# A change to a kernel

A Trainium2 kernel in raw Bass. Each change is traced through the code before it is run; then its result is given, and at the end why.

## The inputs

The reference program's inputs, by name, type and shape:

~~~text
x: float32 [8, 512, 512]
ctx_1024: float32 [8, 512, 512]
g_xattn: float32 [1]
g_ffn: float32 [1]
L0_xattn_Wq: float32 [512, 512]
L0_xattn_bq: float32 [512]
L0_xattn_Wk: float32 [512, 512]
L0_xattn_bk: float32 [512]
L0_xattn_Wv: float32 [512, 512]
L0_xattn_bv: float32 [512]
L0_xattn_Wo: float32 [512, 512]
L0_xattn_bo: float32 [512]
L0_xattn_w1: float32 [64, 3]
L0_xattn_b1: float32 [64]
L0_xattn_w2: float32 [64, 64]
L0_xattn_b2: float32 [64]
L0_xattn_w3: float32 [1, 64]
L0_xattn_b3: float32 [1]
L0_ffn_w1: float32 [2048, 512]
L0_ffn_w2: float32 [512, 2048]
~~~

## The kernel

This version passes the check below. Parts that the changes do not touch are left out, as marked.

~~~python
import math
from contextlib import ExitStack
import concourse.bass as bass
from concourse import mybir
F32 = mybir.dt.float32
F16 = mybir.dt.float16
F8 = mybir.dt.float8e4
ALU = mybir.AluOpType
ACT = mybir.ActivationFunctionType
AX = mybir.AxisListType
P = 128
B, S, D = 8, 512, 512
H, DK = 16, 32
HID = 2048
DH = 64
T = S // P
C = D // P
KC = HID // P
NB = HID // S
G4 = P // DK
EPS = 1e-5
WSCALE = 64.0
QSCALE = 1.0 / math.sqrt(DK)
LOG_T_MIN, LOG_T_MAX = math.log(0.1), math.log(10.0)
SHIFT = 3 * DK
MAGIC = float(3 * 2 ** 22 + 0x6600)
OFFSET = 1536.0
SETS = C * T
A_SETS = 40
A_DENSE = (2,) * (C + T) + (1,) * (T + C)
assert A_SETS + sum(A_DENSE) == H * T
LINKS_NORM, LINKS_W, LINKS_M, LINKS_F = 5 * C, 6, 11, 5 * T
SETUP_STEPS = G4 + 2 + 8
class Turn:
    def __init__(self, step, first):
        self.step, self.first = step, first
    def __add__(self, n):
        return Turn(self.step, self.first + n)
    def __sub__(self, n):
        return Turn(self.step, self.first - n)
    def __mul__(self, n):
        return Turn(self.step * n, self.first * n)
class Waits:
    def __init__(self, eng, stood):
        self.eng, self.stood, self.multiples, self.turn = eng, stood, {}, None
        self.value = eng.alloc_register("wait_value")
    def start_turn(self, turn):
        self.turn, self.fresh = turn, set()
    def wait_ge(self, semaphore, value):
        if not isinstance(value, Turn):
            self.eng.wait_ge(semaphore, value)
            return
        if value.step not in self.fresh:
            if value.step not in self.multiples:
                self.multiples[value.step] = self.eng.alloc_register(f"turn_times_{value.step}")
            self.eng.reg_mul(self.multiples[value.step], self.turn, value.step)
            self.fresh.add(value.step)
        self.eng.reg_add(self.value, self.multiples[value.step], value.first)
        self.eng.wait_ge(semaphore, self.value)
    def stand(self):
        if self.turn is not None and self.fresh:
            self.eng.sem_inc(self.stood, 1)
def bank_uses(has_s, has_p, has_b, has_a):
    def some(stage, count, present=True):
        return [(stage, k) for k in range(count)] if present else []
    uses = some("S", 2, has_s) + some("K", C, has_p) + some("V", T, has_p) + some("W", T, has_b)
    uses += some("X", T, has_p) + some("Q", C, has_p)[:2] + some("xq", T, has_b) + some("Q", C, has_p)[2:]
    if has_b:
        uses += some("up0", NB)
    uses += some("M", 2, has_a)
    if has_b:
        uses += some("up1", NB)
    if has_a:
        uses += [("M", 2)]
    for t in range(T):
        if has_b:
            uses += some(f"turn{t}", 2)
            if t > 0:
                uses += [(f"down{t - 1}", 0)]
            if t + 2 < T:
                uses += some(f"up{t + 2}", NB)
        if has_a and t == 0:
            uses += [("M", 3)]
    uses += some(f"down{T - 1}", 1, has_b)
    return {use: n for n, use in enumerate(uses)}
USES = {-1: bank_uses(False, True, False, False), 0: bank_uses(True, True, False, True),
        1: bank_uses(False, True, True, True), 7: bank_uses(False, False, True, True),
        8: bank_uses(False, False, True, False)}
USES_ALL = len(USES[1])
MM = 4
assert USES_ALL % MM == 0
UNUSED = -(len(USES[-1]) + len(USES[0])) % MM
STARTS = {-1: UNUSED, 0: UNUSED + len(USES[-1]), 1: UNUSED + len(USES[-1]) + len(USES[0])}
STARTS[7] = STARTS[1] + 6 * USES_ALL
STARTS[8] = STARTS[7] + len(USES[7])
def mm_use(i, stage, k=0):
    if isinstance(i, int) and not 1 <= i <= 6:
        n = STARTS[i] + USES[i][stage, k]
        return n % MM, n // MM
    n = STARTS[1] + USES[1][stage, k]
    return n % MM, (i - 1) * (USES_ALL // MM) + n // MM
def nth(b, per, k):
    return (b + 1) * per + k
class Chain:
    def __init__(self, waits, sem, per, b):
        self.waits, self.sem, self.per, self.base, self.n = waits, sem, per, nth(b, per, 0), 0
    def link(self, instruction):
        instruction.then_inc(self.sem, 1)
        self.n += 1
        self.waits.wait_ge(self.sem, self.base + self.n)
    def end(self):
        assert self.n == self.per, (self.n, self.per)
def iterations(eng, waits, body):
    body(-1, 1)
    body(0, 0)
    with eng.Fori(0, 3) as turn:
        waits.start_turn(turn)
        body(Turn(2, 1), 1)
        body(Turn(2, 2), 0)
    waits.turn = None
    body(7, 1)
    body(8, 0)
def stages(i):
    if isinstance(i, int):
        return 0 <= i < B, 1 <= i <= B, i + 1 < B
    return True, True, True
def flamingo_kernel(nc, x, ctxT, g_xattn, g_ffn, WqT, bq, WkT, bk, WvT, bv, WoT, bo,
                    w1T, b1, w2T, b2, w3T, b3, f1T, f2T, out):
    with ExitStack() as ctx:
        def sb(name, shape, dt=F32):
            return ctx.enter_context(nc.sbuf_tensor(name, shape, dt))
        def sem(name):
            return ctx.enter_context(nc.semaphore(name))
# ... lines 134 to 153 left out
        part_pos = region3[:, 0, :]
        part_neg = region3[:, 1, :]
# ... lines 156 to 178 left out
        w2s = sb("w2s", [DH, DH])
# ... lines 180 to 193 left out
        zinv = sb("zinv", [P, S // DK])
# ... lines 195 to 200 left out
        hid1 = sb("hid1", [DH, H])
        hid2 = sb("hid2", [DH, H])
# ... lines 203 to 215 left out
        def bank(name):
            return ctx.enter_context(nc.psum_tensor(name, [P, S], F32))
# ... lines 218 to 221 left out
        mm_ps = mm_own + b_ps
        oz_ps = [mm_own, [o_ps, z_ps]]
# ... lines 224 to 233 left out
        mm_full = [sem(f"mm_full{n}") for n in range(MM)]
        mm_free = [sem(f"mm_free{n}") for n in range(MM)]
        per = {}
        def per_batch(name, events):
            s = sem(name)
            per[name] = (s, events)
            return s
# ... lines 241 to 246 left out
        set_used = per_batch("set_used", SETS)
        o_norm = per_batch("o_norm", C)
        y_sum = per_batch("y_sum", C)
        y_hi = per_batch("y_hi", C)
        y_done = per_batch("y_done", C)
# ... lines 252 to 276 left out
        def slot_of(n):
            return (n % G4) * C + n // G4
        def dense_tiles(point):
            first = A_SETS + sum(A_DENSE[:point])
            return range(first, first + A_DENSE[point])
        def set_tiles(s):
            first = A_SETS * s // SETS
            return {g: first + g for g in range(A_SETS * (s + 1) // SETS - first)}
# ... lines 285 to 288 left out
            def at(b):
                return b if isinstance(b, int) else sp_waits.turn * b.step + b.first
            def load_x(b):
                if isinstance(b, int) and b == 1:
                    sp_waits.wait_ge(f_tern, 8)
                elif not (isinstance(b, int) and b == 0):
                    sp_waits.wait_ge(set_used, nth(b - 2, SETS, SETS))
                sp.dma_start(xin[:, :, :], x[at(b)].rearrange("(t p) d -> p t d", p=P)).then_inc(x_in, 16)
            def load_c(b, c):
                sp_waits.wait_ge(c_done, nth(b, C, c - 1))
                sp.dma_start(cin[:, c % 2, :], ctxT[at(b), c * P:(c + 1) * P, :]) \
                    .then_inc(c_in[c % 2], 16)
            def load_res(b):
                sp_waits.wait_ge(out_done, (b + 1) * 16 * T)
                sp.dma_start(xres[:, :, :], x[at(b)].rearrange("(t p) d -> p t d", p=P)).then_inc(res_in, 16)
            def stack(b, par):
                for stage, dst, s_in, first in ((stage_k, kst[par], kst_in, 0), (stage_q, qst[par], qst_in, C)):
                    sp_waits.wait_ge(qk_lo_done, nth(b, 2 * C, first + C))
                    for slot, part in enumerate((0, 0, 1) if first == 0 else (0, 1, 0)):
                        for g in range(G4):
                            sp.dma_start(dst[slot * DK:(slot + 1) * DK, g * C:(g + 1) * C, :],
                                         stage[g * DK:(g + 1) * DK, part, :, :]).then_inc(s_in, 16)
# ... lines 311 to 353 left out
            def load_w(n, wT):
                sp.dma_start(w_from[n].rearrange("p (c n) -> p c n", c=C),
                             wT.rearrange("(c p) n -> p c n", p=P)).then_inc(w_in[n], 16)
# ... lines 357 to 380 left out
        SMALL_LOADS = 12 * 16
        @block.gpsimd
        def _(pool):
# ... lines 384 to 400 left out
            def split_c(b, c):
                pool_waits.wait_ge(c_in[c % 2], b * (16 * C // 2) + 16 * (c // 2 + 1))
                pool_waits.stand()
                pool.tensor_copy(c_hi[:, c, :], cin[:, c % 2, :]).then_inc(c_half, 1)
                pool_waits.wait_ge(c_half, nth(b, C, c + 1))
                pool.tensor_tensor(c_lo[:, c, :], cin[:, c % 2, :], c_hi[:, c, :], ALU.subtract).then_inc(c_done, 1)
            def split_y(b, G):
                pool_waits.wait_ge(o_norm, nth(b, C, G + 1))
                pool.tensor_tensor(part_pos, part_pos, part_neg, ALU.add).then_inc(y_sum, 1)
                pool_waits.wait_ge(y_sum, nth(b, C, G + 1))
                pool_waits.stand()
                pool.tensor_copy(yT[:, 0, G, :], part_pos).then_inc(y_hi, 1)
                pool_waits.wait_ge(y_hi, nth(b, C, G + 1))
                pool.tensor_tensor(yT[:, 1, G, :], part_pos, yT[:, 0, G, :], ALU.subtract).then_inc(y_done, 1)
            def inverse_deviation(b, mv, mv_done, with_eps, rstd, done):
                pool_waits.wait_ge(mv_done, nth(b, 1, 1))
                pool_waits.stand()
                pool.tensor_scalar(rstd[:, :], mv[:, :, 1], EPS, None, ALU.add).then_inc(with_eps, 1)
                pool_waits.wait_ge(with_eps, nth(b, 1, 1))
                pool.tensor_tensor(rstd[:, :], rstd[:, :], neg_half[:, :], ALU.pow).then_inc(done, 1)
            def body(i, par):
# ... lines 422 to 428 left out
                    ins.then_inc(res_ready, 1)
                for s in range(SETS):
                    if has_b and s % T == 1 and s > 1:
                        split_y(i - 1, s // T - 1)
                    if has_p and s % T == 0:
                        split_c(i + 1, s // T)
                if has_b:
                    split_y(i - 1, C - 1)
                def split_qk(n):
                    pool_waits.wait_ge(qk_hi_done, nth(i + 1, 2 * C, n + 1))
                    stage = stage_k if n < C else stage_q
                    pool.tensor_tensor(stage[:, 1, n % C, :], qk32[:, n % 2, :], stage[:, 0, n % C, :],
                                       ALU.subtract).then_inc(qk_lo_done, 1)
                def split_x(t):
                    pool_waits.wait_ge(x_hi_done, nth(i + 1, T, t + 1))
                    pool.tensor_tensor(x_split[t][:, 1, :], xin[:, t, :], x_split[t][:, 0, :], ALU.subtract) \
                        .then_inc(x_lo_done, 1)
                if has_p:
                    for n in range(C):
                        split_qk(n)
                    inverse_deviation(i + 1, mv1, mv1_done, var1_eps, rstd1, rstd1_done)
                    for t in range(T):
                        split_x(t)
                if has_b:
                    inverse_deviation(i - 1, mv2, mv2_done, var2_eps, rstd2, rstd2_done)
                if has_p:
# ... lines 455 to 466 left out
        def _(act):
            act_waits = Waits(act, stood)
            def weight_hi(n, name):
                act_waits.wait_ge(w_in[name], 16)
                nc.scalar.activation(w_hi[name][:, :, :].rearrange("p c n -> p (c n)"), w_from[name],
                                     ACT.Copy, scale=WSCALE).then_inc(w_hi_done, 1)
# ... lines 473 to 478 left out
            def first_exp(b, k):
                n, t = k // T, k % T
                act_waits.wait_ge(a_max, nth(b, H * T, k + 1))
                act_waits.wait_ge(a_stat, nth(b, H * T, k - 1))
                nc.scalar.activation(etile[:, k % 2, :], a_ps[k % 2][:, :], ACT.Exp,
                                     bias=nmax[:, slot_of(n), t:t + 1], scale=1.0).then_inc(a_exp, 1)
            def second_exp(b, s, g):
                slot = slot_of(G4 * (s // T) + g)
                act_waits.wait_ge(b_full, nth(b, H * T, G4 * s + g + 1))
                if s == 0 and g == 0:
                    act_waits.wait_ge(inv2t_done, nth(b, 1, 1))
                if g == 0:
                    act_waits.wait_ge(set_used, nth(b, SETS, s - 1))
                nc.scalar.activation(probs[:, s % 2, g, :], b_ps[g % 2][:, :], ACT.Exp,
                                     scale=inv2t[:, slot:slot + 1]).then_inc(b_exp, 1)
            def body(i, par):
# ... lines 495 to 505 left out
                def tiles_a(point):
                    for k in dense_tiles(point) if has_a else ():
                        first_exp(i, k)
                def qk_out(n, stage):
                    kq = 1 if n < C else 0
                    bank_n, before = mm_use(i, stage, n % C)
                    act_waits.wait_ge(mm_full[bank_n], before + 1)
                    if n >= 2:
                        act_waits.wait_ge(qk_lo_done, nth(i + 1, 2 * C, n - 1))
                    nc.scalar.activation(qk32[:, n % 2, :], mm_ps[bank_n][:, :], ACT.Identity,
                                         bias=bqk[:, kq, n % C:n % C + 1],
                                         scale=(1.0 if kq else QSCALE) / WSCALE,
                                         accum_out=qksum[1 - par][:, kq * C + n % C:kq * C + n % C + 1]) \
                        .then_inc(mm_free[bank_n], 1)
# ... lines 520 to 541 left out
                for n in range(C):
# ... lines 543 to 545 left out
                    for t in range(1, T, 2) if has_b and n == 1 else ():
                        bank_n, before = mm_use(i, "xq", t)
                        act_waits.wait_ge(mm_full[bank_n], before + 1)
                        nc.scalar.activation(xqT[:, :, t * P:(t + 1) * P], mm_16[bank_n][:, 0:C, :], ACT.Copy,
                                             bias=-OFFSET).then_inc(mm_free[bank_n], 1)
                def mlp(n, hid):
                    bank_n, before = mm_use(i, "M", n + 1)
                    act_waits.wait_ge(mm_full[bank_n], before + 1)
                    nc.scalar.activation(hid[:, :], mm_ps[bank_n][0:DH, 0:H], ACT.Gelu,
                                         bias=b12[:, n:n + 1]).then_inc(mm_free[bank_n], 1)
                def gelus(t):
                    if t >= 2:
                        act_waits.wait_ge(hq_done, nth(i - 1, T, t - 1))
                    if t == 1 and has_p:
                        act_waits.wait_ge(qst_in, (i + 2) * 16 * 3 * G4)
                    for n in range(NB):
                        bank_n, before = mm_use(i, f"up{t}", n)
                        act_waits.wait_ge(mm_full[bank_n], before + 1)
                        nc.scalar.activation(hbuf[t % 2][:, n * S:(n + 1) * S], mm_ps[bank_n][:, :],
                                             ACT.Gelu, scale=xmax[:, 3, t:t + 1]).then_inc(mm_free[bank_n], 1)
                def hidden_out(t):
                    if t == 0 and has_p:
                        act_waits.wait_ge(qk_lo_done, nth(i + 1, 2 * C, 2 * C))
                    if t == 1 and has_p:
                        act_waits.wait_ge(kst_in, (i + 2) * 16 * 3 * G4)
                    bank_n, before = mm_use(i, f"turn{t}", 0)
                    act_waits.wait_ge(mm_full[bank_n], before + 1)
                    nc.scalar.activation(hT[t % 2][:, 0:KC // 2, :], mm_16[bank_n], ACT.Copy, bias=-OFFSET) \
                        .then_inc(mm_free[bank_n], 1)
                if has_b:
                    gelus(0)
                if has_a:
                    bank_n, before = mm_use(i, "M", 0)
                    act_waits.wait_ge(mm_full[bank_n], before + 1)
                    nc.scalar.activation(mrow[:, :], mm_ps[bank_n][0:H * T, 0:P], ACT.Copy) \
                        .then_inc(mm_free[bank_n], 1)
                    mlp(0, hid1)
                if has_b:
                    gelus(1)
                if has_a:
                    mlp(1, hid2)
                if has_b:
                    for t in range(T):
                        hidden_out(t)
                        if t + 2 < T:
                            gelus(t + 2)
                if has_a:
                    act_waits.wait_ge(logt_done, nth(i, 1, 1))
                    nc.scalar.activation(expt[:, :], logt[:, :], ACT.Exp, scale=-1.0).then_inc(expt_done, 1)
            iterations(act, act_waits, body)
        @block.vector
        def _(dve):
            dve_waits = Waits(dve, stood)
            vec = nc.vector
            dve_waits.wait_ge(ident_in, 7)
            for g in range(G4):
                vec.memset(qmask[g * DK:(g + 1) * DK, g:g + 1], 1.0).then_inc(setup_dve, 1)
            for p in range(2):
                vec.memset(kst[p][SHIFT:SHIFT + 1, :, :], 1.0).then_inc(setup_dve, 1)
            def weight_lo(n, name):
                dve_waits.wait_ge(w_hi_done, n + 1)
                vec.scalar_tensor_tensor(out=w_lo[name][:, :, :].rearrange("p c n -> p (c n)"),
                                         in0=w_from[name], scalar=WSCALE,
                                         in1=w_hi[name][:, :, :].rearrange("p c n -> p (c n)"),
                                         op0=ALU.mult, op1=ALU.subtract).then_inc(w_lo_done, 1)
# ... lines 611 to 613 left out
            dve_waits.wait_ge(small_in, SMALL_LOADS)
            vec.tensor_scalar(bqk[:, 0, :], bqk[:, 0, :], QSCALE, None, ALU.mult).then_inc(setup_dve, 1)
            for f, factor in enumerate((1.0 / (S * S), -1.0 / S, 1.0 / (S * (S - 1.0) * (S / 2) ** 2))):
                vec.tensor_scalar(w1r[:, f, :], w1r[:, f, :], factor, None, ALU.mult).then_inc(setup_dve, 1)
            vec.tensor_scalar(w3s[:, :], ones32[0:DH, :], w3c[:, 0:1], None, ALU.mult).then_inc(setup_dve, 1)
            dve_waits.wait_ge(setup_tanh, 1)
            vec.tensor_scalar(bo_row[:, :], bo_row[:, :], tg[:, 0:1], None, ALU.mult).then_inc(setup_dve, 1)
            vec.tensor_scalar(tg_w[:, :], tg[:, 0:1], 1.0 / WSCALE, None, ALU.mult).then_inc(setup_dve, 1)
            vec.tensor_scalar(tg[:, 1:2], tg[:, 1:2], 1.0 / 127.0, None, ALU.mult).then_inc(setup_dve, 1)
            weight_lo(2, "q")
            weight_lo(3, "o")
            def row_max(b, k):
                dve_waits.wait_ge(a_full, nth(b, H * T, k + 1))
                vec.tensor_reduce(nmax[:, slot_of(k // T), k % T:k % T + 1], a_ps[k % 2][:, :], AX.X, ALU.max,
                                  negate=True).then_inc(a_max, 1)
            def row_stat(b, k):
                dve_waits.wait_ge(a_exp, nth(b, H * T, k + 1))
                vec.bn_stats(stat[:, slot_of(k // T) * T + k % T, :], etile[:, k % 2, :]).then_inc(a_stat, 1)
            def tile_a(b, k):
                row_max(b, k)
                if k > 0:
                    row_stat(b, k - 1)
            def normalise(b, G):
                c = Chain(dve_waits, norm_link, LINKS_NORM, b)
                c.n = 5 * G
                dve_waits.wait_ge(set_used, nth(b, SETS, T * (G + 1)))
                dve_waits.wait_ge(y_done, nth(b, C, G))
                c.link(vec.transpose(part_neg, oz_ps[G % 2][1][:, :]))
                c.link(vec.tensor_scalar(zinv[:, :], part_neg.rearrange("p (j c) -> p j c", c=DK)[:, :, 0],
                                         1e-30, None, ALU.max))
                c.link(vec.reciprocal(zinv[:, :], zinv[:, :]))
                c.link(vec.transpose(part_neg, zinv[:, :].unsqueeze(2).broadcast_to([P, S // DK, DK])))
                c.link(vec.scalar_tensor_tensor(out=part_pos, in0=oz_ps[G % 2][0][:, :], scalar=0.0, in1=part_neg,
                                                op0=ALU.max, op1=ALU.mult))
                vec.scalar_tensor_tensor(out=part_neg, in0=oz_ps[G % 2][0][:, :], scalar=0.0, in1=part_neg,
                                         op0=ALU.min, op1=ALU.mult).then_inc(o_norm, 1)
            def features(b, par):
                c = Chain(dve_waits, m_link, LINKS_M, b)
                dve_waits.wait_ge(a_stat, nth(b, H * T, H * T))
                total, diff, square, inv = (mstep[:, k, :] for k in range(4))
                c.link(vec.tensor_tensor(total, stat[:, :, 1], stat[:, :, 4], ALU.add))
                c.link(vec.tensor_tensor(diff, stat[:, :, 1], stat[:, :, 4], ALU.subtract))
                c.link(vec.tensor_tensor(diff, diff, diff, ALU.mult))
                c.link(vec.tensor_tensor(square, stat[:, :, 2], stat[:, :, 5], ALU.add))
                c.link(vec.scalar_tensor_tensor(out=square, in0=diff, scalar=S / 4.0, in1=square,
                                                op0=ALU.mult, op1=ALU.add))
                c.link(vec.tensor_tensor(total, total, total, ALU.mult))
                c.link(vec.reciprocal(inv, total))
                c.link(vec.tensor_tensor(square, square, inv, ALU.mult))
                c.link(vec.tensor_tensor(qkprod[:, :], qksum[par][:, 0:C], qksum[par][:, C:2 * C], ALU.mult))
                c.link(vec.tensor_tensor(feat[:, 0, :].rearrange("p (g c) -> p g c", g=G4),
                                         qkprod[:, :].unsqueeze(1).broadcast_to([P, G4, C]),
                                         qmask[:, :].unsqueeze(2).broadcast_to([P, G4, C]), ALU.mult))
                c.link(vec.tensor_reduce(feat[:, 1, :], nmax[:, :, :], AX.X, ALU.add))
                vec.tensor_reduce(feat[:, 2, :], square.rearrange("p (h t) -> p h t", t=T), AX.X, ALU.add) \
                    .then_inc(feat_done, 1)
                c.end()
            def residual(i, t):
                if t == 0:
                    dve_waits.wait_ge(res_ready, nth(i - 1, 1, 1))
                bank_n, before = mm_use(i, "W", t)
                dve_waits.wait_ge(mm_full[bank_n], before + 1)
                vec.scalar_tensor_tensor(out=xres[:, t, :], in0=mm_ps[bank_n][:, :], scalar=tg_w[:, 0:1],
                                         in1=xres[:, t, :], op0=ALU.mult, op1=ALU.add) \
                    .then_inc(mm_free[bank_n], 1)
            def residual_stat(i, t):
                bank_n, before = mm_use(i, "W", t)
                dve_waits.wait_ge(mm_free[bank_n], before + 1)
                return vec.bn_stats(st6[:, t, :], xres[:, t, :])
            def norm_residual(b, c, has_p):
                dve_waits.wait_ge(mv2_done, nth(b, 1, 1))
                dve_waits.wait_ge(rstd2_done, nth(b, 1, 1))
                if has_p:
                    dve_waits.wait_ge(x_lo_done, nth(b + 2, T, T))
                for t in range(T):
                    ins = vec.tensor_scalar(xq[:, t, :], xres[:, t, :], mv2[:, t, 0:1], rstd2[:, t:t + 1],
                                            ALU.subtract, ALU.mult)
                c.link(ins)
            def quantise_x(b, c):
                c.link(vec.tensor_reduce(xmax[:, 0, :], xq[:, :, :], AX.X, ALU.max, apply_absolute_value=True))
                c.link(vec.tensor_scalar(xmax[:, 0, :], xmax[:, 0, :], EPS, None, ALU.max))
                vec.tensor_scalar(xmax[:, 3, :], xmax[:, 0, :], s1_127[:, 0:1], None, ALU.mult)
                c.link(vec.reciprocal(xmax[:, 1, :], xmax[:, 0, :]))
                c.link(vec.tensor_scalar(xmax[:, 2, :], xmax[:, 1, :], 127.0, None, ALU.mult))
                for t in range(T):
                    vec.tensor_scalar(xq[:, t, :], xq[:, t, :], xmax[:, 2, t:t + 1], MAGIC,
                                      ALU.mult, ALU.add).then_inc(xq_done, 1)
                c.end()
            def norm_x(i, t, has_b):
                b = i + 1
                if t == 0 and has_b:
                    dve_waits.wait_ge(y_done, nth(i - 1, C, C))
                vec.tensor_scalar(x_split[t][:, 0, :], xin[:, t, :], mv1[:, t, 0:1], rstd1[:, t:t + 1],
                                  ALU.subtract, ALU.mult)
                vec.tensor_scalar(xin[:, t, :], xin[:, t, :], mv1[:, t, 0:1], rstd1[:, t:t + 1],
                                  ALU.subtract, ALU.mult).then_inc(x_hi_done, 1)
            def stat_x(b):
                dve_waits.wait_ge(x_in, (b + 1) * 16)
                for t in range(T):
                    ins = vec.bn_stats(st6[:, t, :], xin[:, t, :])
                ins.then_inc(p_link, 1)
                dve_waits.wait_ge(p_link, nth(b, 1, 1))
                dve_waits.stand()
                for t in range(T):
                    ins = vec.bn_aggr(mv1[:, t, :], st6[:, t, :])
                ins.then_inc(mv1_done, 1)
            def qk_hi(i, stage_name, n):
                bank_n, before = mm_use(i, stage_name, n)
                dve_waits.wait_ge(mm_free[bank_n], before + 1)
                stage = stage_q if stage_name == "Q" else stage_k
                vec.tensor_copy(stage[:, 0, n, :], qk32[:, n % 2, :]).then_inc(qk_hi_done, 1)
            def temperature(i):
                bank_n, before = mm_use(i, "M", 3)
                dve_waits.wait_ge(mm_full[bank_n], before + 1)
                vec.tensor_scalar(logt[:, :], mm_ps[bank_n][:, 0:H], b3s[:, 0:1], LOG_T_MAX,
                                  ALU.add, ALU.min).then_inc(mm_free[bank_n], 1)
                dve_waits.wait_ge(mm_free[bank_n], before + 1)
                vec.tensor_scalar(logt[:, :], logt[:, :], LOG_T_MIN, None, ALU.max).then_inc(logt_done, 1)
            def turned_xq(i):
                for t in range(0, T, 2):
                    bank_n, before = mm_use(i, "xq", t)
                    dve_waits.wait_ge(mm_full[bank_n], before + 1)
                    vec.tensor_scalar(xqT[:, :, t * P:(t + 1) * P], mm_16[bank_n][:, 0:C, :], OFFSET, None,
                                      ALU.subtract).then_inc(mm_free[bank_n], 1)
            def quantise_h(i, t):
                b = i - 1
                c = Chain(dve_waits, f_link, LINKS_F, b)
                c.n = 5 * t
                for n in range(NB):
                    bank_n, before = mm_use(i, f"up{t}", n)
                    dve_waits.wait_ge(mm_free[bank_n], before + 1)
                    ins = vec.tensor_reduce(hmax[:, n:n + 1], hbuf[t % 2][:, n * S:(n + 1) * S], AX.X, ALU.max,
                             apply_absolute_value=True)
                c.link(ins)
                c.link(vec.tensor_reduce(hsc[:, 0:1], hmax[:, :], AX.X, ALU.max))
                c.link(vec.tensor_scalar(hsc[:, 1:2], hsc[:, 0:1], EPS, None, ALU.max))
                vec.tensor_scalar(out_scale[:, t:t + 1], hsc[:, 1:2], s2_127[:, 0:1], None, ALU.mult)
                c.link(vec.reciprocal(hsc[:, 2:3], hsc[:, 1:2]))
                c.link(vec.tensor_scalar(hsc[:, 3:4], hsc[:, 2:3], 127.0, None, ALU.mult))
                vec.tensor_scalar(hq, hbuf[t % 2], hsc[:, 3:4], MAGIC, ALU.mult, ALU.add).then_inc(hq_done, 1)
            def turned_h(i, t):
                bank_n, before = mm_use(i, f"turn{t}", 1)
                dve_waits.wait_ge(mm_full[bank_n], before + 1)
                vec.tensor_scalar(hT[t % 2][:, KC // 2:KC, :], mm_16[bank_n], OFFSET, None, ALU.subtract) \
                    .then_inc(mm_free[bank_n], 1)
            def result(i, t):
                bank_n, before = mm_use(i, f"down{t}")
                dve_waits.wait_ge(mm_full[bank_n], before + 1)
                vec.scalar_tensor_tensor(out=xres[:, t, :], in0=mm_ps[bank_n][:, :], scalar=out_scale[:, t:t + 1],
                                         in1=xres[:, t, :], op0=ALU.mult, op1=ALU.add) \
                    .then_inc(mm_free[bank_n], 1)
            def ternary_scales():
                dve_waits.wait_ge(f_abs, 8)
                vec.tensor_reduce(wsum[:, :], wabs[:, :, :], AX.X, ALU.add).then_inc(f_sum, 1)
                for n in range(2):
                    bank_n, before = mm_use(0, "S", n)
                    dve_waits.wait_ge(mm_full[bank_n], before + 1)
                    vec.tensor_scalar(wmean[:, n:n + 1], mm_ps[bank_n][:, 0:1], 1.0 / (HID * D), EPS,
                                      ALU.mult, ALU.max).then_inc(mm_free[bank_n], 1)
                for n in range(2):
                    bank_n, before = mm_use(0, "S", n)
                    dve_waits.wait_ge(mm_free[bank_n], before + 1)
                vec.tensor_scalar(whalf[:, 0, :], wmean[:, :], -0.5, None, ALU.mult)
                vec.tensor_scalar(s1_127[:, :], wmean[:, 0:1], 1.0 / 127.0, None, ALU.mult)
                vec.tensor_scalar(s2_127[:, :], wmean[:, 1:2], tg[:, 1:2], None, ALU.mult)
                vec.tensor_scalar(whalf[:, 1, :], wmean[:, :], 0.5, None, ALU.mult).then_inc(f_sum, 1)
                dve_waits.wait_ge(f_sum, 2)
            def make_ternary(n):
                dve_waits.wait_ge(f_in[n % 2], 16 * (5 + n // 2))
                w, k = wstage[:, n % 2, :], n // 4
                dst = f1[:, n, :] if n < 4 else f2[:, 4 * (n - 4):4 * (n - 3), :].rearrange("p k n -> p (k n)")
                vec.tensor_scalar(dst, w, whalf[:, 0, k:k + 1], None, ALU.is_lt, saturate=False) \
                    .then_inc(f_sum, 1)
                dve_waits.wait_ge(f_sum, 3 + n)
                vec.scalar_tensor_tensor(out=dst, in0=w, scalar=whalf[:, 1, k:k + 1], in1=dst,
                                         op0=ALU.is_gt, op1=ALU.subtract, saturate=False).then_inc(f_tern, 1)
            def body(i, par):
                has_a, has_b, has_p = stages(i)
                for s in range(SETS):
                    for g in range(G4):
                        if has_a and g in set_tiles(s):
                            tile_a(i, set_tiles(s)[g])
                        if has_b and g == 0 and s % T == 1 and s > 1:
                            normalise(i - 1, s // T - 1)
                    if isinstance(i, int) and i == 0:
                        if s == 9:
                            ternary_scales()
                        if s >= 10:
                            make_ternary(s - 10)
                if isinstance(i, int) and i == 0:
                    make_ternary(6)
                    make_ternary(7)
                def tiles_a(point):
                    for k in dense_tiles(point) if has_a else ():
                        tile_a(i, k)
                for n in range(C):
                    tiles_a(n)
                    if has_p:
                        qk_hi(i, "K", n)
                    if has_b and n == 0:
                        normalise(i - 1, C - 1)
                if has_p:
                    stat_x(i + 1)
                for t in range(T):
                    tiles_a(C + t)
                    if has_p:
                        if t == 1:
# ... lines 821 to 834 left out
                if has_b:
                    c.link(residual_stat(i, T - 1))
                    dve_waits.stand()
                    for t in range(T):
                        ins = vec.bn_aggr(mv2[:, t, :], st6[:, t, :])
# ... lines 840 to 848 left out
                        turned_xq(i)
                if has_a:
                    row_stat(i, H * T - 1)
                if has_a:
                    features(i, par)
                if has_b:
                    quantise_h(i, 0)
                for t in range(T):
                    if has_b:
                        turned_h(i, t)
                        if t + 1 < T:
                            quantise_h(i, t + 1)
                        if t > 0:
                            result(i, t - 1)
                    if has_a and t == 0:
                        temperature(i)
                if has_b:
                    result(i, T - 1)
                if has_a:
                    dve_waits.wait_ge(expt_done, nth(i, 1, 1))
                    vec.tensor_scalar(inv2t[:, :], expt[:, :], 0.5 / QSCALE, None, ALU.mult) \
# ... lines 870 to 872 left out
        def _(pe):
            pe_waits = Waits(pe, stood)
            mat = nc.tensor.matmul
            def take(i, stage, k=0):
                bank_n, before = mm_use(i, stage, k)
                if not (isinstance(before, int) and before == 0):
                    pe_waits.wait_ge(mm_free[bank_n], before)
                return bank_n
            def drained(i, stage, k=0):
                bank_n, before = mm_use(i, stage, k)
                pe_waits.wait_ge(mm_free[bank_n], before + 1)
            def split_product(bank_n, left, right, tiles=()):
                tiles = list(tiles)
                if tiles:
                    tiles.pop(0)()
                pairs = [(c, l, r) for c in range(C) for l, r in ((0, 0), (0, 1), (1, 0))]
                for c, l, r in pairs:
                    if tiles and (c, l, r) == pairs[len(pairs) // 2]:
                        tiles.pop(0)()
                    ins = mat(mm_ps[bank_n][:, :], left[l](c), right[r](c),
                              start=(c, l, r) == pairs[0], stop=(c, l, r) == pairs[-1])
                ins.then_inc(mm_full[bank_n], 1)
            def rested(i, has_p, banks):
                for k in range(MM):
                    if mm_ps[mm_use(i, "K" if has_p else "W", k)[0]] in banks:
                        take(i, "K" if has_p else "W", k)
            def score_a(b, par, k):
                slot, t = slot_of(k // T), k % T
                pe_waits.wait_ge(a_exp, nth(b, H * T, k - 1))
                mat(a_ps[k % 2][:, :], qst[par][0:SHIFT, slot, t * P:(t + 1) * P], kst[par][0:SHIFT, slot, :],
                    start=True, stop=True).then_inc(a_full, 1)
            def score_b(b, par, s, g):
                slot, k = slot_of(G4 * (s // T) + g), s % T
                pe_waits.wait_ge(b_exp, nth(b, H * T, G4 * s + g - 1))
                mat(b_ps[g % 2][:, :], kst[par][0:SHIFT + 1, slot, k * P:(k + 1) * P],
                    qst[par][0:SHIFT + 1, slot, :], start=True, stop=True).then_inc(b_full, 1)
# ... lines 909 to 921 left out
            def denominators(s):
                G, k = s // T, s % T
                for g in range(G4):
                    ins = mat(oz_ps[G % 2][1][g * DK:(g + 1) * DK, :], ones32[:, 0:DK], probs[:, s % 2, g, :],
                              start=k == 0, stop=k == T - 1)
                ins.then_inc(set_used, 1)
            def body(i, par):
# ... lines 929 to 955 left out
                def tiles_a(point):
                    return [lambda k=k: score_a(i, par, k) for k in dense_tiles(point)] if has_a else []
                def alone(tiles):
                    for tile in tiles:
                        tile()
# ... lines 961 to 1004 left out
                for n in range(C):
# ... lines 1006 to 1011 left out
                    if has_b and n == 1:
                        for t in range(T):
# ... lines 1014 to 1016 left out
                            for c in range(C):
                                ins = nc.tensor.transpose(mm_16[bank_n][:, c, :], low[:, c * P:(c + 1) * P],
                                                          ident16[:, :])
                            ins.then_inc(mm_full[bank_n], 1)
                def up(t):
                    for n in range(NB):
                        bank_n = take(i, f"up{t}", n)
                        pe_waits.stand()
                        for c in range(C):
                            ins = mat(mm_ps[bank_n][:, :], xqT[:, c, t * P:(t + 1) * P],
                                      f1[:, c, n * S:(n + 1) * S], start=c == 0, stop=c == C - 1)
                        ins.then_inc(mm_full[bank_n], 1)
                def turn(t):
                    pe_waits.wait_ge(hq_done, nth(i - 1, T, t + 1))
                    low = hq.bitcast(F16).rearrange("p (n r) -> p r n", r=2)[:, 0, :]
                    for r in range(2):
                        bank_n = take(i, f"turn{t}", r)
                        for c in range(KC // 2):
                            k = r * (KC // 2) + c
                            ins = nc.tensor.transpose(mm_16[bank_n][:, c, :], low[:, k * P:(k + 1) * P],
                                                      ident16[:, :])
                        ins.then_inc(mm_full[bank_n], 1)
                def down(t):
                    drained(i, f"turn{t}", 0)
                    drained(i, f"turn{t}", 1)
                    bank_n = take(i, f"down{t}")
                    pe_waits.stand()
                    for k in range(KC):
                        ins = mat(mm_ps[bank_n][:, :], hT[t % 2][:, k, :], f2[:, k, :], start=k == 0, stop=k == KC - 1)
                    ins.then_inc(mm_full[bank_n], 1)
                if has_b:
                    for t in range(T):
                        drained(i, "xq", t)
                    up(0)
                if has_a:
                    if isinstance(i, int) and i == 0:
                        pe_waits.wait_ge(setup_dve, SETUP_STEPS)
                    pe_waits.wait_ge(feat_done, nth(i, 1, 1))
                    bank_n = take(i, "M", 0)
                    pe_waits.stand()
                    nc.tensor.transpose(mm_ps[bank_n][0:H * T, 0:P], nmax[:, :, :].rearrange("p h t -> p (h t)"),
                                        ident32[:, :]).then_inc(mm_full[bank_n], 1)
                    bank_n = take(i, "M", 1)
                    for f in range(3):
                        ins = mat(mm_ps[bank_n][0:DH, 0:H], w1r[:, f, :], feat[:, f, :], start=f == 0, stop=f == 2)
                    ins.then_inc(mm_full[bank_n], 1)
                if has_b:
                    up(1)
                if has_a:
                    drained(i, "M", 1)
                    bank_n = take(i, "M", 2)
                    pe_waits.stand()
                    mat(mm_ps[bank_n][0:DH, 0:H], w2s[:, :], hid1[:, :], start=True, stop=True) \
                        .then_inc(mm_full[bank_n], 1)
                for t in range(T):
                    if has_b:
                        turn(t)
                        if t > 0:
                            down(t - 1)
                        if t + 2 < T:
                            up(t + 2)
                    if has_a and t == 0:
                        drained(i, "M", 2)
                        bank_n = take(i, "M", 3)
                        mat(mm_ps[bank_n][:, 0:H], w3s[:, :], hid2[:, :], start=True, stop=True) \
                            .then_inc(mm_full[bank_n], 1)
                if has_b:
                    down(T - 1)
            iterations(pe, pe_waits, body)
def kernel(x, ctx_1024, g_xattn, g_ffn, L0_xattn_Wq, L0_xattn_bq, L0_xattn_Wk, L0_xattn_bk, L0_xattn_Wv,
           L0_xattn_bv, L0_xattn_Wo, L0_xattn_bo, L0_xattn_w1, L0_xattn_b1, L0_xattn_w2, L0_xattn_b2,
# ... lines 1088 to 1091 left out
    def transposed(a):
        return np.ascontiguousarray(np.swapaxes(np.asarray(a), -1, -2))
# ... lines 1094 to 1107 left out
    aps = {n: nc.dram_tensor(f"in_{n}_dram", a.shape, mybir.dt.from_np(a.dtype), kind="ExternalInput").ap()
           for n, a in ins.items()}
    out = nc.dram_tensor("out_0_dram", (B, S, D), F32, kind="ExternalOutput").ap()
# ... lines 1111 to 1114 left out
~~~

## The check

Each version is built for the chip and then run in the instruction-level simulator with its race detector on. The run must end, and the outputs must be finite and agree with the reference within bounds. A version can fail by a data race, a semaphore race, a deadlock, NaN or inf, wrong values, a read of memory that it has not written, or a refusal by the build. The simulator fills memory that was never written with NaN and refuses most reads of bytes that still belong to an earlier tile.

## Change 1, to the kernel above

~~~diff
--- before.py
+++ after.py
@@ -65,13 +65,7 @@
         return [(stage, k) for k in range(count)] if present else []
     uses = some("S", 2, has_s) + some("K", C, has_p) + some("V", T, has_p) + some("W", T, has_b)
     uses += some("X", T, has_p) + some("Q", C, has_p)[:2] + some("xq", T, has_b) + some("Q", C, has_p)[2:]
-    if has_b:
-        uses += some("up0", NB)
-    uses += some("M", 2, has_a)
-    if has_b:
-        uses += some("up1", NB)
-    if has_a:
-        uses += [("M", 2)]
+    uses += some("up0", NB, has_b) + some("up1", NB, has_b) + some("M", 2, has_a)
     for t in range(T):
         if has_b:
             uses += some(f"turn{t}", 2)
@@ -79,8 +73,8 @@
                 uses += [(f"down{t - 1}", 0)]
             if t + 2 < T:
                 uses += some(f"up{t + 2}", NB)
-        if has_a and t == 0:
-            uses += [("M", 3)]
+        if has_a and t < 2:
+            uses += [("M", 2 + t)]
     uses += some(f"down{T - 1}", 1, has_b)
     return {use: n for n, use in enumerate(uses)}
 USES = {-1: bank_uses(False, True, False, False), 0: bank_uses(True, True, False, True),
@@ -574,21 +568,20 @@
                         .then_inc(mm_free[bank_n], 1)
                 if has_b:
                     gelus(0)
+                    gelus(1)
                 if has_a:
                     bank_n, before = mm_use(i, "M", 0)
                     act_waits.wait_ge(mm_full[bank_n], before + 1)
                     nc.scalar.activation(mrow[:, :], mm_ps[bank_n][0:H * T, 0:P], ACT.Copy) \
                         .then_inc(mm_free[bank_n], 1)
                     mlp(0, hid1)
-                if has_b:
-                    gelus(1)
-                if has_a:
-                    mlp(1, hid2)
-                if has_b:
-                    for t in range(T):
+                for t in range(T):
+                    if has_b:
                         hidden_out(t)
                         if t + 2 < T:
                             gelus(t + 2)
+                    if has_a and t == 0:
+                        mlp(1, hid2)
                 if has_a:
                     act_waits.wait_ge(logt_done, nth(i, 1, 1))
                     nc.scalar.activation(expt[:, :], logt[:, :], ACT.Exp, scale=-1.0).then_inc(expt_done, 1)
@@ -633,20 +626,24 @@
                 row_max(b, k)
                 if k > 0:
                     row_stat(b, k - 1)
-            def normalise(b, G):
+            def normalise(b, G, part):
                 c = Chain(dve_waits, norm_link, LINKS_NORM, b)
-                c.n = 5 * G
-                dve_waits.wait_ge(set_used, nth(b, SETS, T * (G + 1)))
-                dve_waits.wait_ge(y_done, nth(b, C, G))
-                c.link(vec.transpose(part_neg, oz_ps[G % 2][1][:, :]))
-                c.link(vec.tensor_scalar(zinv[:, :], part_neg.rearrange("p (j c) -> p j c", c=DK)[:, :, 0],
-                                         1e-30, None, ALU.max))
-                c.link(vec.reciprocal(zinv[:, :], zinv[:, :]))
-                c.link(vec.transpose(part_neg, zinv[:, :].unsqueeze(2).broadcast_to([P, S // DK, DK])))
-                c.link(vec.scalar_tensor_tensor(out=part_pos, in0=oz_ps[G % 2][0][:, :], scalar=0.0, in1=part_neg,
-                                                op0=ALU.max, op1=ALU.mult))
-                vec.scalar_tensor_tensor(out=part_neg, in0=oz_ps[G % 2][0][:, :], scalar=0.0, in1=part_neg,
-                                         op0=ALU.min, op1=ALU.mult).then_inc(o_norm, 1)
+                c.n = 5 * G + (0, 3, 4)[part]
+                o, z = oz_ps[G % 2]
+                if part == 0:
+                    dve_waits.wait_ge(set_used, nth(b, SETS, T * (G + 1)))
+                    dve_waits.wait_ge(y_done, nth(b, C, G))
+                    c.link(vec.transpose(part_neg, z[:, :]))
+                    c.link(vec.tensor_scalar(zinv[:, :], part_neg.rearrange("p (j c) -> p j c", c=DK)[:, :, 0],
+                                             1e-30, None, ALU.max))
+                    c.link(vec.reciprocal(zinv[:, :], zinv[:, :]))
+                elif part == 1:
+                    c.link(vec.transpose(part_neg, zinv[:, :].unsqueeze(2).broadcast_to([P, S // DK, DK])))
+                else:
+                    c.link(vec.scalar_tensor_tensor(out=part_pos, in0=o[:, :], scalar=0.0, in1=part_neg,
+                                                    op0=ALU.max, op1=ALU.mult))
+                    vec.scalar_tensor_tensor(out=part_neg, in0=o[:, :], scalar=0.0, in1=part_neg,
+                                             op0=ALU.min, op1=ALU.mult).then_inc(o_norm, 1)
             def features(b, par):
                 c = Chain(dve_waits, m_link, LINKS_M, b)
                 dve_waits.wait_ge(a_stat, nth(b, H * T, H * T))
@@ -735,7 +732,7 @@
                     dve_waits.wait_ge(mm_full[bank_n], before + 1)
                     vec.tensor_scalar(xqT[:, :, t * P:(t + 1) * P], mm_16[bank_n][:, 0:C, :], OFFSET, None,
                                       ALU.subtract).then_inc(mm_free[bank_n], 1)
-            def quantise_h(i, t):
+            def scale_h(i, t):
                 b = i - 1
                 c = Chain(dve_waits, f_link, LINKS_F, b)
                 c.n = 5 * t
@@ -750,6 +747,11 @@
                 vec.tensor_scalar(out_scale[:, t:t + 1], hsc[:, 1:2], s2_127[:, 0:1], None, ALU.mult)
                 c.link(vec.reciprocal(hsc[:, 2:3], hsc[:, 1:2]))
                 c.link(vec.tensor_scalar(hsc[:, 3:4], hsc[:, 2:3], 127.0, None, ALU.mult))
+            def quantise_h(i, t):
+                b = i - 1
+                if t > 0:
+                    bank_n, before = mm_use(i, f"turn{t - 1}", 1)
+                    dve_waits.wait_ge(mm_full[bank_n], before + 1)
                 vec.tensor_scalar(hq, hbuf[t % 2], hsc[:, 3:4], MAGIC, ALU.mult, ALU.add).then_inc(hq_done, 1)
             def turned_h(i, t):
                 bank_n, before = mm_use(i, f"turn{t}", 1)
@@ -793,8 +795,8 @@
                     for g in range(G4):
                         if has_a and g in set_tiles(s):
                             tile_a(i, set_tiles(s)[g])
-                        if has_b and g == 0 and s % T == 1 and s > 1:
-                            normalise(i - 1, s // T - 1)
+                        if has_b and g < 3 and s % T == 1 and s > 1:
+                            normalise(i - 1, s // T - 1, g)
                     if isinstance(i, int) and i == 0:
                         if s == 9:
                             ternary_scales()
@@ -810,8 +812,8 @@
                     tiles_a(n)
                     if has_p:
                         qk_hi(i, "K", n)
-                    if has_b and n == 0:
-                        normalise(i - 1, C - 1)
+                    if has_b and n < 3:
+                        normalise(i - 1, C - 1, n)
                 if has_p:
                     stat_x(i + 1)
                 for t in range(T):
@@ -852,15 +854,17 @@
                 if has_a:
                     features(i, par)
                 if has_b:
+                    scale_h(i, 0)
                     quantise_h(i, 0)
                 for t in range(T):
                     if has_b:
+                        if t + 1 < T:
+                            scale_h(i, t + 1)
+                            quantise_h(i, t + 1)
                         turned_h(i, t)
-                        if t + 1 < T:
-                            quantise_h(i, t + 1)
                         if t > 0:
                             result(i, t - 1)
-                    if has_a and t == 0:
+                    if has_a and t == 1:
                         temperature(i)
                 if has_b:
                     result(i, T - 1)
@@ -1048,6 +1052,7 @@
                     for t in range(T):
                         drained(i, "xq", t)
                     up(0)
+                    up(1)
                 if has_a:
                     if isinstance(i, int) and i == 0:
                         pe_waits.wait_ge(setup_dve, SETUP_STEPS)
@@ -1060,14 +1065,6 @@
                     for f in range(3):
                         ins = mat(mm_ps[bank_n][0:DH, 0:H], w1r[:, f, :], feat[:, f, :], start=f == 0, stop=f == 2)
                     ins.then_inc(mm_full[bank_n], 1)
-                if has_b:
-                    up(1)
-                if has_a:
-                    drained(i, "M", 1)
-                    bank_n = take(i, "M", 2)
-                    pe_waits.stand()
-                    mat(mm_ps[bank_n][0:DH, 0:H], w2s[:, :], hid1[:, :], start=True, stop=True) \
-                        .then_inc(mm_full[bank_n], 1)
                 for t in range(T):
                     if has_b:
                         turn(t)
@@ -1076,6 +1073,12 @@
                         if t + 2 < T:
                             up(t + 2)
                     if has_a and t == 0:
+                        drained(i, "M", 1)
+                        bank_n = take(i, "M", 2)
+                        pe_waits.stand()
+                        mat(mm_ps[bank_n][0:DH, 0:H], w2s[:, :], hid1[:, :], start=True, stop=True) \
+                            .then_inc(mm_full[bank_n], 1)
+                    if has_a and t == 1:
                         drained(i, "M", 2)
                         bank_n = take(i, "M", 3)
                         mat(mm_ps[bank_n][:, 0:H], w3s[:, :], hid2[:, :], start=True, stop=True) \
~~~

### Trace

1. Hunks in order.
- `bank_uses`: the ring order becomes up0, up1, M0, M1; M2 follows t=0 and M3 follows t=1.
- ACT: `gelus(1)` moves ahead of M0, and `mlp(1, hid2)` moves behind `gelus(2)`. This touches hbuf, hid2 and mm_free.
- DVE `normalise` splits into parts 0, 1, 2 (part_neg, zinv, part_pos, norm_link, o_norm).
- `quantise_h` splits into `scale_h` (hmax, hsc, out_scale, f_link) and `quantise_h` (hq, hq_done), with a new wait on mm_full of `turn{t-1}`,1.
- Set loop: parts run at g=0,1,2. Dense loop: parts run at n=0,1,2.
- DVE tail: scale and quantise of t+1 come before `turned_h(i, t)`; `temperature` moves to t=1.
- PE: up(1) follows up(0); M2 goes to t=0 and M3 to t=1.

2. Does the ring table still agree with PE? For i in 1..6, PE issues up0×4, up1×4, M0, M1, turn0×2, up2×4, M2, turn1×2, down0, up3×4, M3, turn2×2, down1, turn3×2, down2, down3. `bank_uses` lists the same. At i=0 both give M0, M1, M2, M3. The number of uses is unchanged, so `USES_ALL % MM == 0` holds. At i=8 there are no M uses on either side.

3. Can the new tail block? Reuse is four uses back.
- up2_0 needs M0 (mrow), up2_1 needs M1 (mlp 0), up2_2 needs turn0a (`hidden_out(0)`), and up2_3 needs turn0b (`turned_h(0)`). DVE reaches `turned_h(0)` after `quantise_h(1)`, whose wait is turn0b full. That transpose needs hq_done 1 and banks up1_2 and up1_3, freed by `gelus(1)`.
- M2 follows up2_0, freed by `gelus(2)`; ACT runs `mlp(1)` after that.
- M3 follows up3_0, freed by `gelus(3)`, which needs hq_done 2. That is `quantise_h(1)`, already past when DVE reaches `temperature`.
- turn3a follows M3, freed by `temperature` at t=1.
- down3 follows down1, freed by `result(1)` at t=2.
No cycle shows here.

4. Is hq or hsc overwritten early? `quantise_h(t+1)` waits for mm_full of the second `turn{t}` bank. The Trainium skill's TensorE page says matmuls start and complete in program order, so both transposes have read hq by then. The five links of `scale_h` leave c.n at 5t+5, matching LINKS_F = 5T, and the last link waits for hsc[:,3:4] before the multiply that reads it. For hbuf[0], `gelus(2)` still waits for hq_done 1, by which time `scale_h(0)` and `quantise_h(0)` have finished reading it. That suspicion ends well.

5. Does the earlier `gelus(1)` risk anything? It waits for `qst_in, (i + 2) * 16 * 3 * G4`, fed by `stack` on SP. `stack` depends on qk_lo_done, from the Q part of the same body. Where SP's body sends mrow relative to `stack` is left out (311 to 353), so nothing is concluded from it.

6. Are the links of the split `normalise` right? Starts 5G+0, 5G+3, 5G+4 with 3, 1, 1 links reach 5G+5; the sum is 5C = 20. Each part's last link is waited for before the next part, and part_neg is touched by no `tile_a`. In the set loop, s=5 gives `set_tiles(5)` the tiles 12, 13, 14, so `tile_a` stands between the parts. Pool's `split_y(i - 1, 0)` simply waits longer for o_norm. G=0's parts all end within s=5, ahead of G=2's first set at s=8. The data flow is sound.

7. Is the last group, G = C-1 = 3, equally harmless in the dense loop? Take i=1, the first body with both has_b and has_p. The DVE loop over n is now:
- n=0: `tiles_a(0)`, `qk_hi(i, "K", 0)`, part 0.
- n=1: `tiles_a(1)`, `qk_hi(i, "K", 1)`, part 1.
- n=2: `tiles_a(2)`, `qk_hi(i, "K", 2)`, part 2.
Only part 2 has `.then_inc(o_norm, 1)`. So the fourth o_norm increment of batch 0 stands behind `qk_hi(i, "K", 2)` in the DVE stream. Before, all of it stood behind K0 alone.

8. What does `qk_hi(i, "K", 2)` wait for? Its line is `dve_waits.wait_ge(mm_free[bank_n], before + 1)`, the release of the K2 bank. That increment comes from ACT's `qk_out(2, "K")`, `.then_inc(mm_free[bank_n], 1)`. For n=2 ACT first runs `act_waits.wait_ge(qk_lo_done, nth(i + 1, 2 * C, n - 1))`. With i=1 that is nth(2, 8, 1) = 25: one increment beyond the 24 where batch 2 starts counting. K0 and K1 skip this wait, since `if n >= 2` is false, so the first two trips go through.

9. Who gives 25? The printed increment of qk_lo_done is Pool's `split_qk`. The first for batch 2 is `split_qk(0)`. Pool's body has, in order: the set loop, then `if has_b: split_y(i - 1, C - 1)`, and only then `if has_p: for n in range(C): split_qk(n)`. `split_y(0, 3)` opens with `pool_waits.wait_ge(o_norm, nth(b, C, G + 1))` = nth(0, 4, 4) = 8. That is the fourth o_norm increment of batch 0, given by part 2.

10. Could any link be bypassed? Pool's wait is in its own instruction stream ahead of `split_qk(0)`, and GpSimd is a strict FIFO. o_norm values 5, 6, 7 come from G=0, 1, 2 in the set loop at s=5, 9, 13; the eighth can only be G=3. qk32 has two slots, which is why `qk_out(2)` must wait. The K2 bank has one release, in `qk_out`. The call sites of `qk_out` are partly left out (520 to 545), but the wait is inside the function. The cycle is:
- DVE at `qk_hi` K2 waits for ACT `qk_out(2)`.
- ACT waits for Pool `split_qk(0)`.
- Pool waits in `split_y(0, 3)` for o_norm 8.
- o_norm 8 is DVE's part 2, after `qk_hi` K2.
In the old order DVE gave it after K0, which needs no qk_lo_done, so the cycle was open.

11. Could another fault appear first? At i=-1 and i=0 has_b is false, so `normalise` does not run and the ring order agrees. In i=1 the set loop precedes the dense loop and showed nothing; the reordered tail comes after the stuck point. The operands of the split instructions are the old ones, so no build refusal is seen.

12. Weighing: the tail is consistent on the printed lines, with the SP order in step 5 unseen. The dense-loop cycle is certain on every schedule, at the first trip of the loop. The forecast is a deadlock among DVE, ACT and Pool at i=1.

Verdict before the run: it deadlocks (chance of passing: 3 in 100).

### Result

The version deadlocked.

~~~text
DeadlockException: Deadlock detected!
simulate(): machine quiescent with 24 timeline(s) still parked — deadlock:
  core 0 I-1698: parked on SemWait { wait: SyncWait { sync_type: semaphore, id: 161, ant_name: Some("qk_lo_done"), wait_mode: sem_ge_reg, wait_value: None, wait_reg: Some("Activation_wait_value") }, receive_overhead_ns: 8 }
  core 0 I-228: parked on SemWait { wait: SyncWait { sync_type: semaphore, id: 161, ant_name: Some("qk_lo_done"), wait_mode: sem_ge_reg, wait_value: None, wait_reg: Some("SP_wait_value") }, receive_overhead_ns: 0 }
  core 0 I-4004: parked on SemWait { wait: SyncWait { sync_type: semaphore, id: 131, ant_name: Some("mm_free2"), wait_mode: sem_ge_reg, wait_value: None, wait_reg: Some("DVE_wait_value") }, receive_overhead_ns: 7 }
  core 0 I-639: parked on SemWait { wait: SyncWait { sync_type: semaphore, id: 140, ant_name: Some("o_norm"), wait_mode: sem_ge_reg, wait_value: None, wait_reg: Some("Pool_wait_value") }, receive_overhead_ns: 35 }
  core 0 I-7011: parked on SemWait { wait: SyncWait { sync_type: semaphore, id: 135, ant_name: Some("a_exp"), wait_mode: sem_ge_reg, wait_value: None, wait_reg: Some("PE_wait_value") }, receive_overhead_ns: 29 }
[cut]
~~~

## Trying a fix

Steps 7 to 10 found this fault: mm_free2 is the K2 bank, where DVE stands; Activation and SP stand on qk_lo_done, Pool on o_norm. Part 2 has to precede `qk_hi(i, "K", 2)`. DVE had already passed `tiles_a(2)`, so that place is reachable. The message is cut.

~~~diff
--- before.py
+++ after.py
@@ -811,8 +811,8 @@
                 for n in range(C):
                     tiles_a(n)
+                    if has_b and n < 3:
+                        normalise(i - 1, C - 1, n)
                     if has_p:
                         qk_hi(i, "K", n)
-                    if has_b and n < 3:
-                        normalise(i - 1, C - 1, n)
                 if has_p:
                     stat_x(i + 1)
~~~

Part 2 now gives o_norm 8 after K1, which needs no qk_lo_done, so Pool reaches `split_qk(0)` before DVE waits for K2. The link counts stay. Part 0 now stands before K0, whose consumer in Pool waits behind o_norm anyway. The remaining risk is the tail, not yet run with both stages: `gelus(1)` waits for qst_in ahead of M0, and SP's order is left out. A pass is likely. Chance of passing: 82 in 100.

The patched version passed the check.

The run bears out that part 2 ahead of `qk_hi(i, "K", 2)` opens the ring, and that `gelus(1)` ahead of M0 does not block; the patched version was not run on a chip. This cures the fault and keeps the split. No semaphore puts Pool at `split_qk(0)` before DVE starts to wait for K2; what opens the ring is that part 2 gives o_norm 8 ahead of that wait. "Part 2 has to precede" holds only while Pool's order stays: putting `split_y(i - 1, C - 1)` behind `split_qk(0)` would open this ring too. Parts 0 and 1 moved too, unneeded for the ring, so the K0 copy now waits for `set_used`.

## Why change 1 failed

The rule, from the code, is that a wait placed ahead of its own cause in the engines' streams never ends. The passing kernel had the same Pool order, but all of `normalise` for the last group came at n=0, behind K0 alone, which ACT releases without the `qk_lo_done` wait. The semaphores would park a chip the same way (not run).

The trace in hindsight. Steps 7 to 10 decided it, and they hold: the recount gives 25 for `qk_lo_done` and 8 for `o_norm`. The lines that set where these counts start are left out; step 10's values 5, 6 and 7 take `o_norm` to start at 4. Step 10 did not number the K2 bank; it is use 40+2=42, so bank 2, which fits the message.

Step 5 left SP's order open because of left-out lines, and step 10's call sites of `qk_out` are partly unseen. The patched version keeps the reordered tail and the early `gelus(1)`, so in the simulator neither of those blocks. The trace named no second fault, and the run showed none.

To carry over. When a change puts waits ahead of a signal in one engine's stream, as here by spreading a step over later trips of a loop, list the waits that now precede the signal, and follow each through the other engines' streams to see whether one of them stands behind that same signal.
